# A change to a kernel

A Trainium2 kernel in raw Bass for eight cores. Each change is traced through the code before it is run; then its result is given, and at the end why.

## The reference

~~~python
import numpy as np
import jax
import jax.numpy as jnp
def _softmax(x, axis=-1):
    return jax.nn.softmax(x, axis=axis)
def _gelu(x):
    return jax.nn.gelu(x, approximate=True)
def _silu(x):
    return jax.nn.silu(x)
def _sigmoid(x):
    return jax.nn.sigmoid(x)
def _layernorm(x, axis=-1, eps=1e-5):
    m = jnp.mean(x, axis=axis, keepdims=True)
    v = jnp.var(x, axis=axis, keepdims=True)
    return (x - m) / jnp.sqrt(v + eps)
def _scatter_add(tgt, idx, src, axis=0):
    return tgt.at[idx].add(src)
def _segment_sum(src, seg, n):
    return jax.ops.segment_sum(src, seg, n)
kernel_name = 'mk_seq_postln_d1_jaxref_1024_14341f'
def setup_inputs(seed: int = 0):
    np.random.seed(seed)
    _w = jnp.asarray
    def _L0_attn_setup():
        import jax, jax.numpy as jnp
        import numpy as np
        B, S, H = (2, 8192, 1024)
        NUM_HEADS = 16
        HEAD_DIM = H // NUM_HEADS
        KERNEL = 7
        DILATION = 1
        SCALE = 1.0 / np.sqrt(HEAD_DIM)
        key = jax.random.key(seed)
        ks = jax.random.split(key, 9)
        init = 0.02
        return {'hidden_states': jax.random.normal(ks[0], (B, S, H), dtype=jnp.float32), 'w_q': jax.random.normal(ks[1], (H, H), dtype=jnp.float32) * init, 'b_q': jnp.zeros((H,), dtype=jnp.float32), 'w_k': jax.random.normal(ks[2], (H, H), dtype=jnp.float32) * init, 'b_k': jnp.zeros((H,), dtype=jnp.float32), 'w_v': jax.random.normal(ks[3], (H, H), dtype=jnp.float32) * init, 'b_v': jnp.zeros((H,), dtype=jnp.float32), 'w_o': jax.random.normal(ks[4], (H, H), dtype=jnp.float32) * init, 'b_o': jnp.zeros((H,), dtype=jnp.float32)}
    _L0_attn_in = _L0_attn_setup()
    def _L0_ffn_setup():
        import jax, jax.numpy as jnp
        import numpy as np
        B, T, C, E, K = (4, 4096, 1024, 8, 2)
        H = 4 * C
        key = jax.random.key(seed)
        ks = jax.random.split(key, 7)
        s = 0.02
        return {'x': jax.random.normal(ks[0], (B, T, C), jnp.float32), 'gate_w': jax.random.normal(ks[1], (C, E), jnp.float32) * s, 'gate_b': jnp.zeros((E,), jnp.float32), 'w1': jax.random.normal(ks[2], (E, C, H), jnp.float32) * s, 'b1': jnp.zeros((E, H), jnp.float32), 'w2': jax.random.normal(ks[3], (E, H, C), jnp.float32) * s, 'b2': jnp.zeros((E, C), jnp.float32)}
    _L0_ffn_in = _L0_ffn_setup()
    _d = {
        "L0_attn_hidden_states": _L0_attn_in["hidden_states"],
        "L0_attn_w_q": _L0_attn_in["w_q"],
        "L0_attn_b_q": _L0_attn_in["b_q"],
        "L0_attn_w_k": _L0_attn_in["w_k"],
        "L0_attn_b_k": _L0_attn_in["b_k"],
        "L0_attn_w_v": _L0_attn_in["w_v"],
        "L0_attn_b_v": _L0_attn_in["b_v"],
        "L0_attn_w_o": _L0_attn_in["w_o"],
        "L0_attn_b_o": _L0_attn_in["b_o"],
        "L0_ffn_gate_w": _L0_ffn_in["gate_w"],
        "L0_ffn_gate_b": _L0_ffn_in["gate_b"],
        "L0_ffn_w1": _L0_ffn_in["w1"],
        "L0_ffn_b1": _L0_ffn_in["b1"],
        "L0_ffn_w2": _L0_ffn_in["w2"],
        "L0_ffn_b2": _L0_ffn_in["b2"],
    }
    _x0 = _d["L0_attn_hidden_states"]
    _d["L0_attn_hidden_states"] = jax.random.normal(jax.random.fold_in(jax.random.key(seed), 1), (2, 8192, 1024), dtype=_x0.dtype)
    del _x0
    return _d
def reference(L0_attn_hidden_states, L0_attn_w_q, L0_attn_b_q, L0_attn_w_k, L0_attn_b_k, L0_attn_w_v, L0_attn_b_v, L0_attn_w_o, L0_attn_b_o, L0_ffn_gate_w, L0_ffn_gate_b, L0_ffn_w1, L0_ffn_b1, L0_ffn_w2, L0_ffn_b2):
    def _L0_attn_ref(hidden_states, w_q, b_q, w_k, b_k, w_v, b_v, w_o, b_o):
        import jax, jax.numpy as jnp
        import numpy as np
        B, S, H = (2, 8192, 1024)
        NUM_HEADS = 16
        HEAD_DIM = H // NUM_HEADS
        KERNEL = 7
        DILATION = 1
        SCALE = 1.0 / np.sqrt(HEAD_DIM)
        b, s, h = hidden_states.shape
        q = hidden_states @ w_q + b_q
        k = hidden_states @ w_k + b_k
        v = hidden_states @ w_v + b_v
        q = q.reshape(b, s, NUM_HEADS, HEAD_DIM).transpose(0, 2, 1, 3)
        k = k.reshape(b, s, NUM_HEADS, HEAD_DIM).transpose(0, 2, 1, 3)
        v = v.reshape(b, s, NUM_HEADS, HEAD_DIM).transpose(0, 2, 1, 3)
        offsets = (jnp.arange(KERNEL) - KERNEL // 2) * DILATION
        idx = jnp.arange(s)[:, None] + offsets[None, :]
        valid = (idx >= 0) & (idx < s)
        idx_c = jnp.clip(idx, 0, s - 1)
        k_win = k[:, :, idx_c, :]
        v_win = v[:, :, idx_c, :]
        scores = jnp.einsum('bhsd,bhskd->bhsk', q, k_win) * SCALE
        scores = jnp.where(valid[None, None], scores, -jnp.inf)
        attn = jax.nn.softmax(scores, axis=-1)
        out = jnp.einsum('bhsk,bhskd->bhsd', attn, v_win)
        out = out.transpose(0, 2, 1, 3).reshape(b, s, h)
        return out @ w_o + b_o
    def _L0_ffn_ref(x, gate_w, gate_b, w1, b1, w2, b2):
        import jax, jax.numpy as jnp
        import numpy as np
        B, T, C, E, K = (4, 4096, 1024, 8, 2)
        H = 4 * C
        b, t, c = x.shape
        e = gate_w.shape[1]
        xf = x.reshape(-1, c)
        n = xf.shape[0]
        logits = xf @ gate_w + gate_b
        top_w, top_i = jax.lax.top_k(logits, K)
        top_w = jax.nn.softmax(top_w, axis=-1)
        comb = jnp.zeros((n, e), xf.dtype).at[jnp.arange(n)[:, None], top_i].add(top_w)
        out = jnp.zeros_like(xf)
        for ei in range(e):
            h = jax.nn.relu(xf @ w1[ei] + b1[ei])
            y = h @ w2[ei] + b2[ei]
            out = out + comb[:, ei:ei + 1] * y
        return out.reshape(b, t, c)
    x = L0_attn_hidden_states
    x = _layernorm(x + _L0_attn_ref(x, L0_attn_w_q, L0_attn_b_q, L0_attn_w_k, L0_attn_b_k, L0_attn_w_v, L0_attn_b_v, L0_attn_w_o, L0_attn_b_o), axis=-1)
    x = _layernorm(x + _L0_ffn_ref(x, L0_ffn_gate_w, L0_ffn_gate_b, L0_ffn_w1, L0_ffn_b1, L0_ffn_w2, L0_ffn_b2), axis=-1)
    return x
~~~

## The kernel

This version passes the check below. Parts that the changes do not touch are left out, as marked.

~~~python
import numpy as np
from contextlib import ExitStack
import concourse.bass as bass
import concourse.mybir as mybir
from concourse.bass_utils import run_bass_kernel_spmd
from concourse.alu_op_type import AluOpType
F32 = mybir.dt.float32
BF16 = mybir.dt.bfloat16
I32 = mybir.dt.int32
AF = mybir.ActivationFunctionType
AX = mybir.AxisListType
SEQ = 8192
D = 1024
CORE_T = 2048
NE = 8
HF = 4096
NG = 4
# ... lines 18 to 27 left out
CAP = 576
ROWS = 2048
XROWS = NE * ROWS
DMA_SEMS = ("sSET", "sSETp", "sXB0", "sXB1", "sXB2", "sXB3", "sWQA", "sWQB", "sWKA", "sWKB",
# ... lines 32 to 38 stand in the diff
        self.nc = nc
        names = list(DMA_SEMS) + ["sPE", "sACT", "sDVE", "sPL"]
        self.h = {n: stack.enter_context(nc.semaphore(n)) for n in names}
# ... lines 42 to 45 left out
    def op(self, eng, fn, waits=(), inc=None, k=1):
        ev = None
        if inc is not None:
            self.v[inc] += k
            ev = (inc, self.v[inc])
        ws = tuple(w for w in waits if w is not None)
        self.q[eng].append((fn, ws, inc, k))
        return ev
    def flush(self, name):
        q = self.q
        self.q = {e: [] for e in ENGS}
        with self.nc.Block(name) as blk:
            for eng in ENGS:
# ... lines 59 to 61 left out
                def body(engobj, ops=ops, eng=eng):
                    for fn, waits, incname, k in ops:
# ... lines 64 to 72 left out
                            inst.then_inc(self.h[incname], k)
                getattr(blk, _DEC[eng])(body)
        for n in self.v:
# ... lines 76 to 99 stand in the diff
            lambda e: e.dma_start(
                w1b[g][:].rearrange("p (c n) -> p c n", c=8),
                w1_d.ap()[e_i, :, g * GCOLS:(g + 1) * GCOLS].rearrange("(c p) n -> p c n", p=128)),
            waits=[h_ev.get((e_i - 1, g * 8 + 7))], inc="sW1_%d" % g, k=16)
    def load_w2(e_i, g):
        w2_ev[(e_i, g)] = p.op(
            "pool",
            lambda e: e.dma_start(
                w2b[g][:].rearrange("p (c n) -> p c n", c=8),
# ... lines 109 to 156 stand in the diff
        wm = [w1_ev[(e_i, g)]]
        if j >= 2:
            wm.append(relu_ev[(e_i, j - 2)])
        else:
            wm += [xt_ev[(e_i, tt)] for tt in range(TT + 1)]
        for k in range(8):
            for n in range(2):
                last = p.op(
# ... lines 165 to 172 left out
        h_ev[(e_i, j)] = last
        relu_ev[(e_i, j)] = p.op(
            "act",
            lambda e: e.activation(
# ... lines 177 to 189 stand in the diff
            for fs in range(2):
                if t < TT:
                    out = pY[pb][:, fs * 512: fs * 512 + 512]
# ... lines 193 to 196 left out
                last = p.op(
# ... lines 198 to 200 left out
                        w2b[g][:, (j % 8) * D + fs * 512: (j % 8) * D + fs * 512 + 512],
                        start=(j == 0), stop=(j == 31)),
                    waits=w if fs == 0 else (),
# ... lines 204 to 259 stand in the diff
        sb3 = lambda n, s, d: S3.enter_context(nc.sbuf_tensor(name + "_" + n, s, d))
        NB = 4
        xl = [sb3("x%d" % i, [128, D], F32) for i in range(NB)]
# ... lines 263 to 267 left out
        xl_ev, ga_ev, gb_ev, r2_ev, ap_ev, so_ev = ({} for _ in range(6))
        def fetch(t):
            b, par = t % NB, t % 2
            w = [ap_ev.get(t - NB), r2_ev.get(t - NB)]
            xl_ev[t] = p.op("sp", lambda e: e.dma_start(xl[b][:], x1_d.ap()[t * 128: t * 128 + 128, :]),
                            waits=w + [xl_ev.get(t - 2)], inc="sXL%d" % par, k=16)
            ga_ev[t] = p.op("pool", lambda e: e.indirect_dma_start(
                ya[b][:], None, yd_d.ap(),
                bass.IndirectOffsetOnAxis(slot[:, 2 * t: 2 * t + 1], 0)),
                waits=w + [ga_ev.get(t - 2)], inc="sGA%d" % par, k=16)
            gb_ev[t] = p.op("pool", lambda e: e.indirect_dma_start(
                yb[b][:], None, yd_d.ap(),
                bass.IndirectOffsetOnAxis(slot[:, 2 * t + 1: 2 * t + 2], 0)),
                waits=[gb_ev.get(t - 2)], inc="sGB%d" % par, k=16)
        for t in range(3):
            fetch(t)
        for t in range(16):
            b, par, s0 = t % NB, t % 2, (t % NB) * 16
            r1 = p.op("dve", lambda e, b=b, t=t: e.scalar_tensor_tensor(
# ... lines 287 to 297 left out
            ln = p.op("act", lambda e, s0=s0: e.activation(
                st[:, s0 + 14: s0 + 15], st[:, s0 + 13: s0 + 14], AF.Ln, scale=1.0, bias=eps_ap),
                waits=[ag], inc="sACT")
            rs = p.op("act", lambda e, s0=s0: e.activation(
                st[:, s0 + 14: s0 + 15], st[:, s0 + 14: s0 + 15], AF.Exp, scale=-0.5),
                waits=[ln], inc="sACT")
            nm = p.op("dve", lambda e, s0=s0: e.scalar_tensor_tensor(
                st[:, s0 + 15: s0 + 16], st[:, s0 + 12: s0 + 13], -1.0, st[:, s0 + 14: s0 + 15],
                AluOpType.mult, AluOpType.mult), waits=[rs], inc="sDVE")
            ap_ev[t] = p.op("act", lambda e, b=b, par=par, s0=s0: e.activation(
                og[par][:], ya[b][:], AF.Identity, scale=st[:, s0 + 14: s0 + 15],
                bias=st[:, s0 + 15: s0 + 16]), waits=[nm, so_ev.get(t - 2)], inc="sACT")
            if t + 3 < 16:
                fetch(t + 3)
            so_ev[t] = p.op("sp", lambda e, par=par, t=t: e.dma_start(
                out_d.ap()[t * 128: t * 128 + 128, :], og[par][:]),
                waits=[ap_ev[t]], inc="sO%d" % par, k=16)
        p.op("sp", lambda e: e.nop(), waits=[("sO0", p.v["sO0"]), ("sO1", p.v["sO1"])])
# ... lines 316 to 324 stand in the diff
            sb4 = lambda n, s, d: S4.enter_context(nc.sbuf_tensor("g_" + n, s, d))
            ps4 = lambda n, s, d: S4.enter_context(nc.psum_tensor("g_" + n, s, d))
            sem = lambda n: S4.enter_context(nc.semaphore("g" + n))
# ... lines 328 to 334 left out
            b2f = sb4("b2f", [128, D], F32)
            b1 = sb4("b1", [128, 32], F32)
            cur = sb4("cur", [1, 4], I32)
            ys = sb4("ys", [128, D], F32)
# ... lines 339 to 341 left out
            fX, fW, fV, fP, fA, fD, fS, fC, fG = (sem(n) for n in ("X", "W", "V", "P", "A", "D", "S", "C", "G"))
            nc.vector.memset(xs[:], 0.0).then_inc(fD, 1)
            nc.vector.memset(ys[:], 0.0).then_inc(fD, 1)
            nc.sync.wait_ge(fD, 2)
            with nc.Fori(0, XROWS // 128) as z:
                nc.sync.dma_start(xg_d.ap()[bass.ds(z * 128, 128), :], xs[:]).then_inc(fX, 16)
                nc.sync.dma_start(yg_d.ap()[bass.ds(z * 128, 128), :], ys[:]).then_inc(fX, 16)
                nc.sync.wait_ge(fX, 32)
                nc.all_engine_barrier()
                nc.gpsimd.sem_clear(fX)
                nc.all_engine_barrier()
            for t in range(16):
                nc.gpsimd.dma_start(xs[:], v["x1_d"].ap()[t * 128:(t + 1) * 128, :]).then_inc(fG, 16)
                nc.gpsimd.wait_ge(fG, 16 + 48 * t)
                for k in range(2):
                    nc.gpsimd.indirect_dma_start(
                        xg_d.ap(), bass.IndirectOffsetOnAxis(v["slot"][:, 2 * t + k: 2 * t + k + 1], 0),
# ... lines 359 to 368 stand in the diff
            nc.all_engine_barrier()
            with nc.Fori(0, NE) as ex:
                nc.sync.dma_start(cur[0:1, 0:1], cnt_d.ap()[:, bass.ds(ex, 1)]).then_inc(fX, 16)
                nc.sync.wait_ge(fX, 16)
                nc.all_engine_barrier()
                nc.gpsimd.sem_clear(fX)
                nc.all_engine_barrier()
# ... lines 376 to 384 stand in the diff
                        nc.tensor.wait_ge(fX, 48)
                        for c in range(8):
                            tr = nc.tensor.transpose(pT[:, c * 128:(c + 1) * 128], xs[:, c * 128:(c + 1) * 128], id_bf[:])
                        tr.then_inc(fP, 1)
                        nc.scalar.wait_ge(fX, 48)
                        nc.scalar.wait_ge(fP, 1)
                        nc.scalar.copy(xT[:], pT[:]).then_inc(fA, 1)
                        for g in range(NG):
# ... lines 393 to 418 left out
                            for j in range(8):
                                nc.scalar.activation(
                                    hb[:, j * 128:(j + 1) * 128], pHg[:, j * 128:(j + 1) * 128], AF.Relu,
                                    bias=b1[:, g * 8 + j:g * 8 + j + 1], scale=1.0).then_inc(fA, 1)
# ... lines 423 to 444 left out
class Attn:
    def __init__(self, p, v, sb, ps):
# ... lines 447 to 452 left out
        self.pb = [sb("pb%d" % i, [128, D], BF16) for i in range(2)]
# ... lines 454 to 456 left out
        self.xr = [sb("xr%d" % i, [128, D], F32) for i in range(4)]
# ... lines 458 to 460 left out
        self.sm = [sb("sm%d" % i, [128, 16], F32) for i in range(2)]
        self.st = [sb("st%d" % i, [128, 20], F32) for i in range(4)]
        self.lgs = sb("lgs", [128, 16 * NE], F32)
# ... lines 464 to 470 stand in the diff
        self.pO = ps("pO", [128, 1024], F32)
        self.pj = [ps("pj%d" % i, [128, 512], F32) for i in range(2)]
# ... lines 473 to 479 left out
        self.rt_ev = None
# ... lines 481 to 500 left out
    def load_x(self, n):
        c, i, r, rows = self.tiles[n]
# ... lines 503 to 506 left out
    def x_trans(self, n):
        c, i, r, rows = self.tiles[n]
        b, k = n % 4, self.tr_bank()
        id_bf = self.v["id_bf"]
        for d in range(8):
            ev = self.p.op(
# ... lines 513 to 527 left out
    def qk(self, c, w, j):
# ... lines 529 to 532 left out
        for d in range(8):
            ev = self.p.op(
# ... lines 535 to 641 left out
    def o_trans(self, u):
# ... lines 643 to 660 left out
        src = self.tr[k][:].rearrange("p (d n) -> p d n", d=8)
        dst = self.oT[:].rearrange("p (d n) -> p d n", d=8)
        first = segs[0][0]
        last = segs[-1][0] + segs[-1][2] - 1
# ... lines 665 to 674 left out
    def value_bias(self):
        p, v = self.p, self.v
        for f in range(2):
            k = self.pj_bank()
            for part in range(2):
                for d in range(8):
                    ev = p.op(
# ... lines 682 to 699 left out
    def o_proj(self, t):
        p = self.p
        b, st = t % 4, self.st[t % 4]
        xr = self.xr[b]
# ... lines 704 to 706 left out
        for f in range(2):
            k = self.pj_bank()
            for d in range(8):
                ev = p.op(
# ... lines 711 to 716 left out
            a = self.pj_free[k] = p.op(
                "dve", lambda e, f=f, k=k: e.tensor_add(xr[:, f * 512: f * 512 + 512], self.pj[k][:],
                                                        xr[:, f * 512: f * 512 + 512]),
                waits=[ev, self.xa_ev[t]], inc="sDVE")
            bn.append(p.op("dve", lambda e, f=f: e.bn_stats(st[:, f * 6: f * 6 + 6],
                                                            xr[:, f * 512: f * 512 + 512]),
                           waits=[a, self.ap_ev.get(t - 4)], inc="sDVE"))
        self.bn_ev[t] = bn[1]
    def norm(self, t, cast):
        p = self.p
        b, st = t % 4, self.st[t % 4]
        xr = self.xr[b]
        ag = p.op("dve", lambda e: e.bn_aggr(st[:, 12:14], st[:, 0:12]), waits=[self.bn_ev[t]], inc="sDVE")
        ln = p.op("act", lambda e: e.activation(st[:, 14:15], st[:, 13:14], AF.Ln, scale=1.0, bias=self.v["eps"]),
                  waits=[ag], inc="sACT")
        rs = p.op("act", lambda e: e.activation(st[:, 14:15], st[:, 14:15], AF.Exp, scale=-0.5),
                  waits=[ln], inc="sACT")
        nm = p.op("dve", lambda e: e.scalar_tensor_tensor(
            st[:, 15:16], st[:, 12:13], -1.0, st[:, 14:15], AluOpType.mult, AluOpType.mult),
            waits=[rs], inc="sDVE")
# ... lines 737 to 745 stand in the diff
            inc="sDVE" if cast == "dve" else "sPL")
    def gate(self, t):
        p = self.p
        k = self.tr_bank()
        for d in range(8):
            ev = p.op(
# ... lines 752 to 757 left out
        self.x1_ev[t] = self.tr_free[k] = p.op(
            "act", lambda e, k=k: e.copy(x1T[:], self.tr[k][:]), waits=[ev, self.g_pe.get(t - 2)], inc="sACT")
    def logits(self, t):
# ... lines 761 to 763 left out
        for d in range(8):
            ev = p.op(
# ... lines 766 to 774 left out
    def route_masks(self, t0, n):
        p = self.p
        dv = lambda fn, w: p.op("dve", fn, waits=w, inc="sDVE")
# ... lines 778 to 780 left out
        rs = [self.rs[:, i * 4: i * 4 + n] for i in range(6)]
# ... lines 782 to 791 left out
        e = dv(lambda e: e.scalar_tensor_tensor(rw[2], rw[1], self.v["neg"], lg, AluOpType.mult, AluOpType.add), [e])
# ... lines 793 to 816 left out
    def route_slots(self, t0, n):
        p = self.p
        dv = lambda fn, w: p.op("dve", fn, waits=w, inc="sDVE")
        g3 = lambda ap: ap.rearrange("p (g e) -> p g e", e=NE)
        rw = [g3(self.rw[:, i * 32: i * 32 + n * NE]) for i in range(8)]
        rs = [self.rs[:, i * 4: i * 4 + n] for i in range(6)]
        sl = self.v["slot"][:].rearrange("p (t k) -> p t k", k=2)
# ... lines 824 to 827 left out
        s_ev = dv(lambda e: e.reduce_max(sl[:, t0:t0 + n, 1], rw[7], axis=AX.X), [e, f])
        for t in range(t0, t0 + n):
            for q in range(2):
                self.sc_ev[t] = p.op(
# ... lines 832 to 835 left out
                    waits=[s_ev, self.cb_ev[t], self.v["z_done"][0]], inc="sSC%d" % (t % 8), k=16)
        for g in range(n):
            self.ms_ev = dv(lambda e, g=g: e.tensor_add(self.msum[:], self.msum[:],
                                                        self.msk[:, (t0 + g) * NE:(t0 + g + 1) * NE]),
                            [self.rp_ev, self.ms_ev])
        d_ev = dv(lambda e: e.tensor_sub(rs[2], rs[1], rs[0]), [self.mk_ev])
        x_ev = p.op("act", lambda e: e.activation(rs[3], rs[2], AF.Exp), waits=[d_ev], inc="sACT")
# ... lines 843 to 853 stand in the diff
                 waits=[ev, self.rt_ev], inc="sDVE")
        p.op("dve", lambda e: e.tensor_copy(cnts[:, 0:8], self.rw[:, 0:8]), waits=[f], inc="sDVE")
# ... lines 856 to 867 stand in the diff
    wA = v["wA"]
    def load_w(key, i, src, sem, c0, c1):
        w_ev[key] = p.op("pool", lambda e: e.dma_start(
            wA[i][:].rearrange("p (c n) -> p c n", c=8)[:, :, c0:c1],
            src.ap().rearrange("(c p) n -> p c n", p=128)[:, :, c0:c1]), inc=sem, k=16)
    a.ms_ev = p.op("dve", lambda e: e.tensor_scalar(a.msum[:], v["consts"][:, 12:20], 1.0 / 128, None, AluOpType.mult),
                   waits=[v["ev_setup"]], inc="sDVE")
    a.rt_ev = None
# ... lines 876 to 902 left out
    for c, w0, s0, s1 in ((1, 1, 0, 2), (2, 0, 3, 6), (3, 0, 7, 10), (4, 0, 11, 14)):
# ... lines 904 to 981 left out
    p.op("pool", lambda e: e.nop(), waits=[("sSC%d" % i, p.v["sSC%d" % i]) for i in range(8)])
    p.op("sp", lambda e: e.nop(), waits=[("sX1S%d" % i, p.v["sX1S%d" % i]) for i in range(4)])
    p.flush("attention")
def zero_lists(p, v, waits):
    z = p.op("dve", lambda e: e.memset(v["zz"][:], 0.0), inc="sDVE")
    for ex in range(NE):
        zdst = v["xg_d"].ap()[ex * ROWS: ex * ROWS + CAP, :].rearrange("r n -> (r n)").rearrange(
            "(p r c) -> p r c", p=128, c=512)
        ev = p.op("sp", lambda e, zdst=zdst: e.dma_start(
# ... lines 991 to 996 stand in the diff
    wq_d = nc.dram_tensor("wq", [D, D], F32, kind="ExternalInput")
    wk_d = nc.dram_tensor("wk", [D, D], F32, kind="ExternalInput")
    wv_d = nc.dram_tensor("wv", [D, D], F32, kind="ExternalInput")
    wo_d = nc.dram_tensor("wo", [D, D], F32, kind="ExternalInput")
    w1_d = nc.dram_tensor("w1", [NE, D, HF], F32, kind="ExternalInput")
    w2_d = nc.dram_tensor("w2", [NE, HF, D], F32, kind="ExternalInput")
# ... lines 1003 to 1006 left out
    bo_d = nc.dram_tensor("bo", [1, D], F32, kind="ExternalInput")
    gb_d = nc.dram_tensor("gb", [1, NE], F32, kind="ExternalInput")
# ... lines 1009 to 1019 stand in the diff
    with ExitStack() as S0:
# ... lines 1021 to 1034 stand in the diff
            with ExitStack() as SA:
                sb = lambda n, s, d: SA.enter_context(nc.sbuf_tensor("a_" + n, s, d))
                ps = lambda n, s, d: SA.enter_context(nc.psum_tensor("a_" + n, s, d))
# ... lines 1038 to 1051 left out
                for dst, src in ((id_bf[:], ident_d.ap()), (gwb[:], gw_d.ap()), (rt[:], rt_d.ap())):
                    ev_setup_p = p.op("pool", lambda e, dst=dst, src=src: e.dma_start(dst, src),
                                      inc="sSETp", k=16)
# ... lines 1055 to 1060 stand in the diff
                e2 = p.op("dve", lambda e: e.tensor_sub(bvr[:], bv[:], r8(bvw[0])[:, :, 0]), waits=[e1], inc="sDVE")
                bvw_ev = p.op("dve", lambda e: e.tensor_copy(r8(bvw[1]), bc8(bvr[:])), waits=[e2], inc="sDVE")
# ... lines 1063 to 1069 stand in the diff
    return nc
def _make_masks(chunk):
    i = np.arange(128)[:, None]
# ... lines 1073 to 1075 left out
    last = band & ((w <= 60) | (i < 64)) if chunk == 3 else band
    return np.concatenate([np.where(m, 0.0, NEG) for m in (first, band, last)], axis=1).astype(np.float32)
def kernel(L0_attn_hidden_states, L0_attn_w_q, L0_attn_b_q, L0_attn_w_k, L0_attn_b_k,
           L0_attn_w_v, L0_attn_b_v, L0_attn_w_o, L0_attn_b_o, L0_ffn_gate_w,
           L0_ffn_gate_b, L0_ffn_w1, L0_ffn_b1, L0_ffn_w2, L0_ffn_b2):
    f32 = np.float32
    arr = lambda a: np.ascontiguousarray(np.asarray(a, dtype=f32))
    x = arr(L0_attn_hidden_states).reshape(16384, D)
# ... lines 1084 to 1090 stand in the diff
    consts[:, 12:20] = np.arange(8) * float(ROWS)
    rt = np.ones((128, 256), dtype=f32)
    rt[:, 0:128] = np.triu(rt[:, 0:128], 1)
# ... lines 1094 to 1102 left out
    for c in range(8):
        batch, chunk = c // 4, c % 4
        r0 = batch * SEQ + chunk * CORE_T
# ... lines 1106 to 1119 left out
~~~

## The check

Each version is built for the chip and then run in the instruction-level simulator with its race detector on. The run must end, and the outputs must be finite and agree with the reference within bounds. A version can fail by a data race, a semaphore race, a deadlock, NaN or inf, wrong values, a read of memory that it has not written, or a refusal by the build. The simulator fills memory that was never written with NaN and refuses most reads of bytes that still belong to an earlier tile. The race detector takes semaphore waits and drains, with what follows from them, as order. Queue order serves between TensorE's matmuls and transposes, except in the row-tile case below; on another engine it does not order a compute instruction's write after an earlier compute instruction's read, whatever the distance. It also counts as data races, when nothing orders them, two engines on one PSUM bank and 32-partition quadrant, reads included; two matmuls from different row tiles of one tiling mode into one bank and quadrant; and two Pool instructions in which different Q7 cores both read or both write the same 16 partitions, the cores being counted from each operand's start partition. A wait on an engine's compute instruction covers its earlier compute instructions. Most reads of SBUF or PSUM bytes last written under another tensor's name are refused, padding included.

## Change 1, to the kernel above

~~~diff
--- before.py
+++ after.py
@@ -32,7 +32,8 @@
             "sWV", "sWO", "sXR0", "sXR1", "sXR2", "sXR3", "sZ",
             "sX1S0", "sX1S1", "sX1S2", "sX1S3", "sSC0", "sSC1", "sSC2", "sSC3", "sSC4", "sSC5", "sSC6", "sSC7",
             "sW1_0", "sW1_1", "sW1_2", "sW1_3", "sW2_0", "sW2_1", "sW2_2", "sW2_3",
-            "sXG", "sB2", "sYS0", "sYS1", "sXL0", "sXL1", "sGA0", "sGA1", "sGB0", "sGB1",
+            "sXG", "sB2", "sYS0", "sYS1", "sYS2", "sYS3", "sYS4", "sG0", "sG1", "sG2", "sG3", "sG4",
+            "sLI", "sLS", "sLL", "sXL0", "sXL1", "sGA0", "sGA1", "sGB0", "sGB1",
             "sO0", "sO1")
 class Prog:
     def __init__(self, nc, stack):
@@ -76,24 +77,35 @@
             if n not in DMA_SEMS:
                 self.floor[n] = self.v[n]
 def emit_experts(nc, p, S2, v, w1_ev):
-    w1_d, w2_d, b2_d, xg_d, yd_d = v["w1_d"], v["w2_d"], v["b2_d"], v["xg_d"], v["yd_d"]
-    id_bf, b1pc = v["id_bf"], v["b1pc"]
+    w1_d, w2_d, b2_d, xg_d, out_d, l_d = v["w1_d"], v["w2_d"], v["b2_d"], v["xg_d"], v["out_d"], v["l_d"]
+    id_bf, b1pc, eps = v["id_bf"], v["b1pc"], v["eps"]
     HC = CAP // 2
     sb2 = lambda n, s, d: S2.enter_context(nc.sbuf_tensor("m_" + n, s, d))
     ps2 = lambda n, s, d: S2.enter_context(nc.psum_tensor("m_" + n, s, d))
+    TT = CAP // 128
+    REM = CAP - TT * 128
     w1b = v["wA"]
     w2b = [sb2("w2b%d" % i, [128, 8 * D], BF16) for i in range(NG)]
     hT = sb2("hT", [128, 32 * CAP], BF16)
-    xgs = sb2("xgs", [128, 5 * D], BF16)
+    xgs = sb2("xgs", [128, TT * D + 512], BF16)
     xgT = sb2("xgT", [128, 8 * CAP], BF16)
-    ysb = [sb2("ysb%d" % i, [128, D], F32) for i in range(2)]
+    zb = [sb2("z%d" % i, [128, D if i < TT else 512], F32) for i in range(TT + 1)]
     b2f = sb2("b2f", [128, D], F32)
-    b2h = sb2("b2h", [128, 512], F32)
+    lst = sb2("lst", [128, NE * (TT + 1) * 4], I32)
+    oms = sb2("oms", [128, NE * (TT + 1)], F32)
+    rix = sb2("rix", [128, NE], I32)
+    fst = sb2("fst", [128, (TT + 1) * 20], F32)
     pH = [ps2("pH%d" % i, [128, 1024], F32) for i in range(2)]
     pY = [ps2("pY%d" % i, [128, 1024], F32) for i in range(2)]
-    TT = CAP // 128
-    REM = CAP - TT * 128
-    w2_ev, h_ev, relu_ev, y_ev, xg_ev, xt_ev, ev_ev, st_ev, b2_ev, tr_ev = ({} for _ in range(10))
+    lst4 = lst[:].rearrange("p (e t n) -> p e t n", e=NE, t=TT + 1)
+    lsf4 = lst[:].bitcast(F32).rearrange("p (e t n) -> p e t n", e=NE, t=TT + 1)
+    w2_ev, h_ev, relu_ev, y_ev, xg_ev, xt_ev, b2_ev, tr_ev = ({} for _ in range(8))
+    g_ev, mix_ev, z_ev, ms_ev, ap_ev, st_ev = ({} for _ in range(6))
+    limits = {}
+    def limit(e, n):
+        if n not in limits:
+            limits[n] = e.to_reg(n)
+        return limits[n]
     def load_w1(e_i, g):
         w1_ev[(e_i, g)] = p.op(
             "pool",
@@ -109,48 +121,131 @@
                 w2_d.ap()[e_i, g * GCOLS:(g + 1) * GCOLS, :].rearrange("(c p) n -> p c n", p=128)),
             waits=[y_ev.get((e_i - 1, TT, g))], inc="sW2_%d" % g, k=16)
     def load_xg(e_i):
-        prev = [tr_ev.get((e_i - 1, TT))]
         p.op("sp",
              lambda e: e.dma_start(
                  xgs[:, 0:TT * D].rearrange("p (t n) -> p t n", t=TT),
                  xg_d.ap()[e_i * ROWS: e_i * ROWS + TT * 128, :].rearrange("(t p) n -> p t n", p=128)),
-             waits=prev, inc="sXG", k=16)
-        xg_ev[e_i] = p.op(
-            "sp",
-            lambda e: e.dma_start(
-                xgs[0:REM, TT * D:(TT + 1) * D],
-                xg_d.ap()[e_i * ROWS + TT * 128: e_i * ROWS + CAP, :]),
-            waits=(), inc="sXG", k=16)
+             waits=[tr_ev.get((e_i - 1, TT))], inc="sXG", k=16)
+        for h in range(2):
+            xg_ev[e_i] = p.op(
+                "sp",
+                lambda e, h=h: e.dma_start(
+                    xgs[h * 64: h * 64 + REM, TT * D: TT * D + 512],
+                    xg_d.ap()[e_i * ROWS + TT * 128: e_i * ROWS + CAP, h * 512: h * 512 + 512]),
+                waits=(), inc="sXG", k=16)
     def load_b2(e_i):
-        pv = [ev_ev.get((e_i - 1, TT))]
-        row = b2_d.ap()[e_i:e_i + 1, :]
-        p.op("sp", lambda e: e.dma_start(b2f[:], row.to_broadcast([128, D])),
-             waits=pv, inc="sB2", k=16)
-        for q in range(2):
-            b2_ev[e_i] = p.op(
-                "sp",
-                lambda e, q=q: e.dma_start(b2h[q * 64:(q + 1) * 64, :],
-                                           row[:, q * 512:(q + 1) * 512].to_broadcast([64, 512])),
-                waits=(), inc="sB2", k=16)
+        b2_ev[e_i] = p.op("sp", lambda e: e.dma_start(b2f[:], b2_d.ap()[e_i:e_i + 1, :].to_broadcast([128, D])),
+                          waits=[mix_ev.get((e_i - 1, i)) for i in (TT, TT - 1)], inc="sB2", k=16)
+    def scatter_lists():
+        for t in range(16):
+            for k in range(2):
+                ev = p.op("pool", lambda e, t=t, k=k: e.indirect_dma_start(
+                    l_d.ap(), bass.IndirectOffsetOnAxis(v["slot"][:, 2 * t + k: 2 * t + k + 1], 0),
+                    v["rec"][:, (2 * t + k) * 4: (2 * t + k) * 4 + 4], None),
+                    waits=[("sLI", p.v["sLI"])], inc="sLS", k=16)
+        return ev
+    def load_lists(scattered):
+        for e_i in range(NE):
+            p.op("sp", lambda e, e_i=e_i: e.dma_start(
+                lst4[:, e_i, 0:TT, :],
+                l_d.ap()[e_i * ROWS: e_i * ROWS + TT * 128, :].rearrange("(t p) n -> p t n", p=128)),
+                waits=[scattered], inc="sLL", k=16)
+            for h in range(2):
+                ev = p.op("sp", lambda e, e_i=e_i, h=h: e.dma_start(
+                    lst4[h * 64: h * 64 + REM, e_i, TT, :],
+                    l_d.ap()[e_i * ROWS + TT * 128: e_i * ROWS + CAP, :]), waits=(), inc="sLL", k=16)
+        o = p.op("dve", lambda e: e.tensor_scalar(
+            oms[:].rearrange("p (e t) -> p e t", e=NE), lsf4[:, :, :, 2], -1.0, 1.0, AluOpType.mult, AluOpType.add),
+            waits=[ev], inc="sDVE")
+        r = p.op("dve", lambda e: e.tensor_scalar(
+            rix[:], lst4[:, :, TT, 0], 2.0, v["half"], AluOpType.mult, AluOpType.add),
+            waits=[ev], inc="sDVE")
+        return [ev, r, o]
+    def index(e_i, t):
+        if t < TT:
+            return out_d.ap(), lst4[:, e_i, t, 0:1], CORE_T - 1
+        return out_d.ap().rearrange("r (h n) -> (r h) n", h=2), rix[:, e_i: e_i + 1], 2 * CORE_T - 1
+    def fetch(e_i, t):
+        src, ix, top = index(e_i, t)
+        g_ev[(e_i, t)] = p.op(
+            "pool", lambda e: e.indirect_dma_start(
+                zb[t][:], None, src, bass.IndirectOffsetOnAxis(ix, 0), bounds_check=limit(e, top), oob_is_err=False),
+            waits=lists + [st_ev.get((e_i - 1, i)) for i in range(TT + 1)], inc="sG%d" % t, k=16)
+    def store(e_i, t):
+        dst, ix, top = index(e_i, t)
+        st_ev[(e_i, t)] = p.op(
+            "pool", lambda e: e.indirect_dma_start(
+                dst, bass.IndirectOffsetOnAxis(ix, 0), zb[t][:], None, bounds_check=limit(e, top), oob_is_err=False),
+            waits=[ap_ev[(e_i, t)]], inc="sYS%d" % t, k=16)
+    def mix(e_i, t):
+        z = zb[t]
+        parts = [(0, 128, 0, D)] if t < TT else [(h * 64, h * 64 + 64, h * 512, h * 512 + 512) for h in range(2)]
+        for r0, r1, c0, c1 in parts:
+            w = lsf4[r0:r1, e_i, t, 1:2]
+            mix_ev[(e_i, t)] = p.op(
+                "dve", lambda e, w=w, r0=r0, r1=r1, c0=c0, c1=c1: e.scalar_tensor_tensor(
+                    z[r0:r1, 0:c1 - c0], b2f[r0:r1, c0:c1], w, z[r0:r1, 0:c1 - c0], AluOpType.mult, AluOpType.add),
+                waits=[g_ev[(e_i, t)], b2_ev[e_i]], inc="sDVE")
+    def add_y(e_i, t):
+        z, pb, n = zb[t], pY[t % 2], D if t < TT else 512
+        c = lambda i, k=1, r0=0, r1=128: fst[r0:r1, t * 20 + i: t * 20 + i + k]
+        w, s = lsf4[:, e_i, t, 1:2], lsf4[:, e_i, t, 2:3]
+        dv = lambda fn, waits: p.op("dve", fn, waits=waits, inc="sDVE")
+        a = z_ev[(e_i, t)] = dv(lambda e: e.scalar_tensor_tensor(z[:], pb[:, 0:n], w, z[:], AluOpType.mult, AluOpType.add),
+                                [y_ev[(e_i, t, NG - 1)], mix_ev[(e_i, t)]])
+        for q in range(n // 512):
+            b = dv(lambda e, q=q: e.bn_stats(c(6 * q, 6), z[:, q * 512: q * 512 + 512]),
+                   [a, ap_ev.get((e_i - 1, t))])
+        m = dv(lambda e: e.bn_aggr(c(12, 2), c(0, 6 * (n // 512))), [b])
+        if t < TT:
+            ms_ev[(e_i, t)] = dv(lambda e: e.scalar_tensor_tensor(
+                c(16), c(12), -1.0, s, AluOpType.mult, AluOpType.mult), [m])
+        else:
+            x1 = dv(lambda e: e.tensor_copy(c(6, 2, 0, 64), c(12, 2, 64, 128)), [m])
+            x2 = dv(lambda e: e.tensor_copy(c(6, 2, 64, 128), c(12, 2, 0, 64)), [m])
+            s2 = dv(lambda e: e.tensor_add(c(8, 2), c(12, 2), c(6, 2)), [x1, x2])
+            d1 = dv(lambda e: e.tensor_sub(c(10), c(12), c(6)), [x1, x2])
+            d2 = dv(lambda e: e.scalar_tensor_tensor(c(11), c(10), 0.5, c(10), AluOpType.mult, AluOpType.mult), [d1])
+            dv(lambda e: e.tensor_add(c(13), c(9), c(11)), [s2, d2])
+            ms_ev[(e_i, t)] = dv(lambda e: e.scalar_tensor_tensor(
+                c(16), c(8), -0.5, s, AluOpType.mult, AluOpType.mult), [s2])
+    def finish(e_i, t):
+        z = zb[t]
+        c = lambda i: fst[:, t * 20 + i: t * 20 + i + 1]
+        s, o = lsf4[:, e_i, t, 2:3], oms[:, e_i * (TT + 1) + t: e_i * (TT + 1) + t + 1]
+        ac = lambda fn, waits: p.op("act", fn, waits=waits, inc="sACT")
+        l = ac(lambda e: e.activation(c(14), c(13), AF.Ln, scale=1.0 if t < TT else 0.5, bias=eps), [ms_ev[(e_i, t)]])
+        r = ac(lambda e: e.activation(c(14), c(14), AF.Exp, scale=-0.5), [l])
+        k = ac(lambda e: e.activation(c(15), c(14), AF.Identity, scale=s, bias=o), [r])
+        b = ac(lambda e: e.activation(c(17), c(16), AF.Identity, scale=c(15)), [k])
+        ap_ev[(e_i, t)] = ac(lambda e: e.activation(z[:], z[:], AF.Identity, scale=c(15), bias=c(17)), [b])
     def gather_T(e_i, tt):
         rows = 128 if tt < TT else REM
-        bank = pH[tt % 2][:, 0:512].bitcast(BF16)
+        bank = pH[tt % 2][:].bitcast(BF16)
         wt = [xg_ev[e_i], xt_ev.get((e_i, tt - 2))]
         if tt < 2:
             wt += [relu_ev.get((e_i - 1, 30 + tt)), h_ev.get((e_i - 1, 31))]
         for c in range(8):
+            if tt < TT:
+                src, idn, o = xgs[:, tt * D + c * 128: tt * D + c * 128 + 128], id_bf[:], c * 128
+            else:
+                h = c // 4
+                src = xgs[h * 64: h * 64 + 64, TT * D + (c % 4) * 128: TT * D + (c % 4) * 128 + 128]
+                idn = id_bf[h * 64: h * 64 + 64, h * 64: h * 64 + 64]
+                o = h * D + (c % 4) * 128
             last = p.op(
                 "pe",
-                lambda e, c=c: e.transpose(bank[:, c * 128: c * 128 + rows],
-                                           xgs[0:rows, tt * D + c * 128: tt * D + c * 128 + 128],
-                                           id_bf[0:rows, 0:rows]),
+                lambda e, src=src, idn=idn, o=o: e.transpose(bank[:, o: o + rows], src, idn),
                 waits=wt if c == 0 else (), inc="sPE" if c == 7 else None)
         tr_ev[(e_i, tt)] = last
+        dst = xgT[:].rearrange("p (c n) -> p c n", c=8)[:, :, tt * 128: tt * 128 + rows]
+        if tt < TT:
+            got = bank[:, 0:D].rearrange("p (c n) -> p c n", c=8)
+        else:
+            dst = dst.rearrange("p (h c) n -> p h c n", h=2)
+            got = bank.rearrange("p (h c n) -> p h c n", h=2, c=8)[:, :, 0:4, 0:rows]
         xt_ev[(e_i, tt)] = p.op(
-            "dve",
-            lambda e: e.tensor_copy(
-                xgT[:].rearrange("p (c n) -> p c n", c=8)[:, :, tt * 128: tt * 128 + rows],
-                bank.rearrange("p (c n) -> p c n", c=8)[:, :, 0:rows]),
+            "dve", lambda e: e.tensor_copy(dst, got),
             waits=[last, h_ev.get((e_i - 1, 31))], inc="sDVE")
     def up(e_i, j):
         g, b = j // 8, j % 2
@@ -177,13 +272,11 @@
                 hT[:, j * CAP:(j + 1) * CAP].rearrange("p (n c) -> p n c", n=2),
                 pH[b][:].rearrange("p (n c) -> p n c", n=2)[:, :, 0:HC],
                 AF.Relu, bias=b1pc[:, e_i * 32 + j: e_i * 32 + j + 1], scale=1.0),
-            waits=[last, y_ev.get((e_i - 1, TT, 3))], inc="sACT")
+            waits=[last, y_ev.get((e_i - 1, TT, NG - 1))], inc="sACT")
     def down(e_i, t):
         pb = t % 2
-        n_ev = 5 * e_i + t
-        ys = n_ev % 2
         wm = [relu_ev[(e_i, 31)],
-              ev_ev.get((e_i, t - 2)) if t >= 2 else ev_ev.get((e_i - 1, TT if t == 0 else TT - 1))]
+              z_ev.get((e_i, t - 2)) if t >= 2 else z_ev.get((e_i - 1, TT if t == 0 else TT - 1))]
         for j in range(32):
             g = j // 8
             w = (wm if j == 0 else []) + ([w2_ev[(e_i, g)]] if j % 8 == 0 else [])
@@ -204,56 +297,55 @@
                     inc="sPE" if (fs == 1 and j % 8 == 7) else None)
             if j % 8 == 7:
                 y_ev[(e_i, t, g)] = last
-        wd = [last, b2_ev[e_i], st_ev.get(n_ev - 2)]
-        if t < TT:
-            ev_ev[(e_i, t)] = p.op(
-                "dve",
-                lambda e: e.tensor_add(ysb[ys][:], pY[pb][:], b2f[:]),
-                waits=wd, inc="sDVE")
-            st_ev[n_ev] = p.op(
-                "sp",
-                lambda e: e.dma_start(
-                    yd_d.ap()[e_i * CAP + t * 128: e_i * CAP + t * 128 + 128, :], ysb[ys][:]),
-                waits=[ev_ev[(e_i, t)]], inc="sYS%d" % ys, k=16)
-        else:
-            ev_ev[(e_i, t)] = p.op(
-                "dve",
-                lambda e: e.tensor_add(ysb[ys][:, 0:512], pY[pb][:, 0:512], b2h[:]),
-                waits=wd, inc="sDVE")
-            for q in range(2):
-                st_ev[n_ev] = p.op(
-                    "sp",
-                    lambda e, q=q: e.dma_start(
-                        yd_d.ap()[e_i * CAP + TT * 128:(e_i + 1) * CAP, q * 512:(q + 1) * 512],
-                        ysb[ys][q * 64:(q + 1) * 64, 0:512]),
-                    waits=[ev_ev[(e_i, t)]], inc="sYS%d" % ys, k=16)
     load_xg(0)
     load_b2(0)
     for g in range(NG):
         if (0, g) not in w1_ev:
             load_w1(0, g)
-    for g in range(NG):
-        load_w2(0, g)
     for tt in range(TT + 1):
         gather_T(0, tt)
+    lists = None
     for e_i in range(NE):
         nxt = e_i + 1 < NE
         if nxt:
             load_xg(e_i + 1)
         for j in range(32):
             up(e_i, j)
-        if nxt:
-            for g in range(NG):
-                load_w1(e_i + 1, g)
+            if j == 3:
+                if e_i == 0:
+                    scattered = scatter_lists()
+                    load_w2(0, 0)
+                    load_w2(0, 1)
+                    lists = load_lists(scattered)
+                else:
+                    finish(e_i - 1, TT)
+                    store(e_i - 1, TT)
+                    load_w2(e_i, 1)
+                for t in range(TT + 1):
+                    fetch(e_i, t)
+                load_w2(e_i, 2)
+                load_w2(e_i, 3)
+            if nxt and j % 8 == 7:
+                load_w1(e_i + 1, j // 8)
         for t in range(TT + 1):
+            mix(e_i, t)
+        for t in range(TT):
             down(e_i, t)
+            add_y(e_i, t)
+            finish(e_i, t)
+            store(e_i, t)
             if nxt:
                 gather_T(e_i + 1, t)
         if nxt:
             load_b2(e_i + 1)
-            for g in range(NG):
-                load_w2(e_i + 1, g)
-    p.op("sp", lambda e: e.nop(), waits=[("sYS0", p.v["sYS0"]), ("sYS1", p.v["sYS1"])])
+        down(e_i, TT)
+        add_y(e_i, TT)
+        if nxt:
+            gather_T(e_i + 1, TT)
+            load_w2(e_i + 1, 0)
+    finish(NE - 1, TT)
+    store(NE - 1, TT)
+    p.op("pool", lambda e: e.nop(), waits=[("sYS%d" % i, p.v["sYS%d" % i]) for i in range(TT + 1)])
     p.flush("experts")
 def emit_combine(nc, p, x1_d, yd_d, out_d, slot, cw, scr, consts, name):
     with ExitStack() as S3:
@@ -316,9 +408,8 @@
         p.flush(name)
 def emit_general(nc, p, v):
     w1_d, w2_d, b2_d, b1_d = v["w1_d"], v["w2_d"], v["b2_d"], v["b1pc_d"]
-    xg_d, yd_d, yg_d, cnts, id_bf, cnt_d = (v[n] for n in ("xg_d", "yd_d", "yg_d", "cnts", "id_bf", "cnt_d"))
+    xg_d, yg_d, cnts, id_bf, cnt_d = (v[n] for n in ("xg_d", "yg_d", "cnts", "id_bf", "cnt_d"))
     why = "a count of at most ROWS tokens"
-    base = CAP // 128 * 128
     most = nc.values_load(cnts[0:1, 8:9], min_val=0, max_val=ROWS, skip_runtime_bounds_check_because=why)
     with nc.If(most > CAP):
         with ExitStack() as S4:
@@ -359,10 +450,7 @@
                         xs[:], None).then_inc(fG, 16)
                 nc.gpsimd.wait_ge(fG, 48 + 48 * t)
             nc.sync.dma_start(cnt_d.ap(), cnts[0:1, 0:NE]).then_inc(fX, 16)
-            for e_i in range(NE):
-                nc.sync.dma_start(yg_d.ap()[e_i * ROWS: e_i * ROWS + CAP, :],
-                                  yd_d.ap()[e_i * CAP:(e_i + 1) * CAP, :]).then_inc(fX, 16)
-            nc.sync.wait_ge(fX, 16 + 16 * NE)
+            nc.sync.wait_ge(fX, 16)
             nc.all_engine_barrier()
             for f in (fX, fD):
                 nc.gpsimd.sem_clear(f)
@@ -376,9 +464,9 @@
                 n_e = nc.values_load(cur[0:1, 0:1], min_val=0, max_val=ROWS,
                                      skip_runtime_bounds_check_because=why)
                 nc.all_engine_barrier()
-                with nc.If(n_e > CAP):
-                    with nc.Fori(0, (ROWS - base) // 128) as i:
-                        r0 = ex * ROWS + i * 128 + base
+                with nc.If(n_e > 0):
+                    with nc.Fori(0, ROWS // 128) as i:
+                        r0 = ex * ROWS + i * 128
                         nc.sync.dma_start(xs[:], xg_d.ap()[bass.ds(r0, 128), :]).then_inc(fX, 16)
                         nc.sync.dma_start(b2f[:], b2_d.ap()[bass.ds(ex, 1), :].to_broadcast([128, D])).then_inc(fX, 16)
                         nc.sync.dma_start(b1[:], b1_d.ap()[:, bass.ds(ex * 32, 32)]).then_inc(fX, 16)
@@ -464,7 +552,6 @@
         self.rw = sb("rw", [128, 8 * 32], F32)
         self.rs = sb("rs", [128, 6 * 4], F32)
         self.rank8 = sb("rank8", [128, 32], F32)
-        self.slf = sb("slf", [128, 32], F32)
         self.msk = sb("msk", [128, 16 * NE], BF16)
         self.msum = sb("msum", [128, NE], BF16)
         self.pS = ps("pS", [128, 1024], F32)
@@ -737,9 +824,10 @@
         self.ap_ev[t] = p.op(
             "act", lambda e: e.activation(xr[:], xr[:], AF.Identity, scale=st[:, 14:15], bias=st[:, 15:16]),
             waits=[nm], inc="sACT")
-        self.xs_ev[t] = p.op(
-            "sp", lambda e: e.dma_start(self.v["x1_d"].ap()[t * 128: t * 128 + 128, :], xr[:]),
-            waits=[self.ap_ev[t]], inc="sX1S%d" % b, k=16)
+        for dst in (self.v["x1_d"], self.v["out_d"]):
+            self.xs_ev[t] = p.op(
+                "sp", lambda e, dst=dst: e.dma_start(dst.ap()[t * 128: t * 128 + 128, :], xr[:]),
+                waits=[self.ap_ev[t]], inc="sX1S%d" % b, k=16)
         self.cb_ev[t] = p.op(
             cast, lambda e: e.tensor_copy(self.x1b[t % 8][:], xr[:]),
             waits=[self.ap_ev[t], self.sc_ev.get(t - 8), self.x1_pe.get(t - 8)],
@@ -843,11 +931,16 @@
         c3 = self.v["cw"][:].rearrange("p (t k) -> p t k", k=2)
         e = dv(lambda e: e.tensor_single_scalar(rs[4], rs[3], 1.0, AluOpType.add), [x_ev])
         c_ev = dv(lambda e: e.reciprocal(c3[:, t0:t0 + n, 0], rs[4]), [e])
-        self.rt_ev = dv(lambda e: e.tensor_mul(c3[:, t0:t0 + n, 1], rs[3], c3[:, t0:t0 + n, 0]), [c_ev])
+        self.rt_ev = c_ev = dv(lambda e: e.tensor_mul(c3[:, t0:t0 + n, 1], rs[3], c3[:, t0:t0 + n, 0]), [c_ev])
+        rec = self.v["rec"][:].bitcast(F32).rearrange("p (t k n) -> p t k n", k=2, n=4)[:, t0:t0 + n]
+        s0, s1 = sl[:, t0:t0 + n, 0], sl[:, t0:t0 + n, 1]
+        dv(lambda e: e.tensor_copy(rec[:, :, :, 1], c3[:, t0:t0 + n]), [c_ev])
+        dv(lambda e: e.tensor_tensor(rec[:, :, 0, 2], s0, s1, AluOpType.is_gt), [s_ev])
+        dv(lambda e: e.tensor_tensor(rec[:, :, 1, 2], s0, s1, AluOpType.is_lt), [s_ev])
     def counts(self):
         p = self.p
         k = self.pj_bank()
-        cnts, cslot = self.v["cnts"], self.v["cslot"]
+        cnts = self.v["cnts"]
         ev = p.op("pe", lambda e: e.matmul(self.pj[k][:, 0:8], self.v["rt"][:, 128:256], self.msum[:],
                                            start=True, stop=True), waits=[self.ms_ev, self.pj_free[k]], inc="sPE")
         f = p.op("dve", lambda e: e.tensor_sub(self.rw[:, 0:8], self.pj[k][:, 0:8], self.v["consts"][:, 12:20]),
@@ -856,12 +949,6 @@
         c = p.op("dve", lambda e: e.reduce_max(self.rs[:, 0:1], self.rw[:, 0:8], axis=AX.X),
                  waits=[f], inc="sDVE")
         p.op("dve", lambda e: e.tensor_copy(cnts[:, 8:9], self.rs[:, 0:1]), waits=[c], inc="sDVE")
-        c = p.op("dve", lambda e: e.scalar_tensor_tensor(
-            self.slf[:], self.rank8[:], float(ROWS - CAP), self.v["slot"][:], AluOpType.mult, AluOpType.add),
-            waits=[self.rt_ev], inc="sDVE")
-        p.op("dve", lambda e: e.tensor_scalar(
-            cslot[:], self.slf[:], -8.0 * (ROWS - CAP), float(NE * CAP - 1),
-            AluOpType.add, AluOpType.min), waits=[c], inc="sDVE")
 def emit_attention(p, v, sb, ps):
     a = Attn(p, v, sb, ps)
     w_ev = v["w_ev"]
@@ -991,6 +1078,15 @@
             zdst, v["zz"][:].unsqueeze(1).to_broadcast([128, CAP * D // 65536, 512])),
             waits=[z] + waits, inc="sZ", k=16)
     v["z_done"].append(ev)
+    f = p.op("dve", lambda e: e.memset(v["far"][:], 1 << 20), inc="sDVE")
+    for ex in range(NE):
+        ev = p.op("sp", lambda e, ex=ex: e.dma_start(
+            v["l_d"].ap()[ex * ROWS: ex * ROWS + 640, :].rearrange("(p r) n -> p (r n)", p=128), v["far"][:]),
+            waits=[f], inc="sLI", k=16)
+    rec = v["rec"][:].rearrange("p (t k n) -> p t k n", k=2, n=4)
+    m = p.op("dve", lambda e: e.memset(v["rec"][:], 0), inc="sDVE")
+    for k in range(2):
+        p.op("dve", lambda e, k=k: e.tensor_copy(rec[:, :, k, 0], v["tokf"]), waits=[m], inc="sDVE")
 def build_nc():
     nc = bass.Bass("TRN2", target_bir_lowering=False)
     xh_d = nc.dram_tensor("xh", [CORE_T + 6, D], F32, kind="ExternalInput")
@@ -1009,11 +1105,11 @@
     b2_d = nc.dram_tensor("b2", [NE, D], F32, kind="ExternalInput")
     rt_d = nc.dram_tensor("rt", [128, 256], F32, kind="ExternalInput")
     masks_d = nc.dram_tensor("masks", [128, 3 * 64], F32, kind="ExternalInput")
-    consts_d = nc.dram_tensor("consts", [128, 24], F32, kind="ExternalInput")
+    consts_d = nc.dram_tensor("consts", [128, 44], F32, kind="ExternalInput")
     ident_d = nc.dram_tensor("ident", [128, 128], F32, kind="ExternalInput")
     out_d = nc.dram_tensor("out", [CORE_T, D], F32, kind="ExternalOutput")
     xg_d = nc.dram_tensor("xg", [XROWS, D], BF16)
-    yd_d = nc.dram_tensor("yd", [NE * CAP, D], F32)
+    l_d = nc.dram_tensor("ld", [XROWS, 4], I32)
     yg_d = nc.dram_tensor("yg", [XROWS, D], F32)
     x1_d = nc.dram_tensor("x1d", [CORE_T, D], F32)
     cnt_d = nc.dram_tensor("cntd", [1, NE], I32)
@@ -1021,14 +1117,14 @@
         sbp = lambda n, s, d: S0.enter_context(nc.sbuf_tensor("s_" + n, s, d))
         p = Prog(nc, S0)
         id_bf = sbp("id_bf", [128, 128], BF16)
-        consts = sbp("consts", [128, 24], F32)
+        consts = sbp("consts", [128, 44], F32)
         b1pc = sbp("b1pc", [128, NE * 32], F32)
         slot = sbp("slot", [128, 32], I32)
-        cslot = sbp("cslot", [128, 32], I32)
+        rec = sbp("rec", [128, 128], I32)
         cw = sbp("cw", [128, 32], F32)
         cnts = sbp("cnts", [128, 16], I32)
         scr = sbp("scr", [128, 16], F32)
-        eps, neg = consts[:, 0:1], consts[:, 1:2]
+        eps, neg, tokf, half = consts[:, 0:1], consts[:, 1:2], consts[:, 24:40], consts[:, 40:41]
         w_ev, w1_ev = {}, {}
         with ExitStack() as SW:
             wA = [SW.enter_context(nc.sbuf_tensor("s_wA%d" % i, [128, 8 * D], BF16)) for i in range(4)]
@@ -1055,6 +1151,7 @@
                 bvr = sb("bvr", [128, 8], F32)
                 bvw = [sb("bvw%d" % i, [128, D], BF16) for i in range(2)]
                 z_done = []
+                far = sb("far", [128, 20], I32)
                 bc8 = lambda ap: ap.unsqueeze(2).to_broadcast([128, 8, 128])
                 r8 = lambda t: t[:].rearrange("p (d n) -> p d n", d=8)
                 e1 = p.op("dve", lambda e: e.tensor_copy(r8(bvw[0]), bc8(bv[:])), waits=[ev_setup], inc="sDVE")
@@ -1063,7 +1160,6 @@
                 emit_attention(p, locals(), sb, ps)
             with ExitStack() as S2:
                 emit_experts(nc, p, S2, locals(), w1_ev)
-        emit_combine(nc, p, x1_d, yd_d, out_d, cslot, cw, scr, consts, "cmb")
         emit_general(nc, p, locals())
         p.op("sp", lambda e: e.nop(), waits=[("sO0", p.v["sO0"]), ("sO1", p.v["sO1"])])
         p.flush("fin")
@@ -1084,7 +1180,9 @@
     gw_r = arr(arr(L0_ffn_gate_w).reshape(8, 128, 8).transpose(1, 0, 2).reshape(128, 64))
     b1_pc = arr(arr(L0_ffn_b1).reshape(8, 32, 128).transpose(2, 0, 1).reshape(128, 256))
     heads = lambda a: arr(a.reshape(-1, 8, 2, 64).transpose(0, 2, 1, 3).reshape(-1, D))
-    consts = np.zeros((128, 24), dtype=f32)
+    consts = np.zeros((128, 44), dtype=f32)
+    consts[:, 24:40] = np.arange(16)[None, :] * 128 + np.arange(128)[:, None]
+    consts[:, 40] = np.arange(128) // 64
     consts[:, 0] = 1e-5
     consts[:, 1] = NEG
     consts[:, 4:12] = 8.0 - np.arange(8)
~~~

### Trace

1. The hunks, in order.
- `DMA_SEMS` gains sYS2-4, sG0-4, sLI, sLS, sLL.
- `emit_experts` drops `ysb`, `b2h`, shrinks `xgs`, adds `zb[0..4]`, `lst`, `oms`, `rix`, `fst`.
- `load_xg` splits the 64-row remainder over partition halves; `load_b2` is one DMA. New: `scatter_lists`, `load_lists`, `fetch`, `store`, `mix`, `add_y`, `finish`. `gather_T` uses both banks of `pH` for tt=4.
- `up`: 3 becomes NG-1.
- `down` waits on `z_ev`; the `yd` stores go; the main loop is reordered.
- `emit_general`: `yd` copy removed, recomputes from row 0.
- `slf` removed. `norm` also stores `xr` to `out_d`.
- `route_slots` fills `rec` fields 1, 2. `counts` loses `cslot`.
- `zero_lists` writes `far` into `l_d` and fills `rec` field 0.
- `consts` widens to 44; `l_d`, `rec`, `far` added; `emit_combine("cmb")` removed.

2. Space in the expert phase, per partition. Removed: `ysb` 8192, `b2h` 2048, `xgs` 1024, `cslot` 128 = 11392. Added: `zb` 4×4096+2048 = 18432, `lst` 640, `oms` 160, `rix` 32, `fst` 400, `rec` 512, `consts` 80 = 20256. Large items: `wA` 65536, `w2b` 65536, `hT` 36864, `xgs` 9216, `xgT` 9216, `b2f` 4096, `zb` 18432 = 208896. Small: 1232 plus persistent 256+176+1024+128+512+128+64+64 = 2352. Total 212480 against 208 KiB = 212992, the usable size that the Trainium skill's page "SBUF — State Buffer" gives. It fits by a few hundred bytes on the printed allocations, before padding.

3. `rec` writers. Memset `m`, then field 0 copies wait `m`. The copies read `tokf` in `consts` with only `waits=[m]`; `e1` waited `ev_setup` on DVE earlier, before `emit_attention`, so the load is covered. `route_slots` writes fields 1, 2 after waits on later sDVE events, which cover `m`. The reads in `scatter_lists` lie in the next block, after `p.flush("attention")`; the flush body is partly left out.

4. `l_d`. Eight `far` DMAs give sLI = 128; every scatter waits `p.v["sLI"]`, the full count. Slots are unique, so the 32 scatters write disjoint rows. `load_lists` waits `scattered` = (sLS, 512), the full count; the DVE ops wait (sLL, 384), also full. Rows read reach 575, rows written reach 639. Empty slots hold 1<<20, above both bounds (2047, and 4095 for `rix` = 2^21+half), so they are skipped. As F32 bits 0x00100000 is a tiny finite weight.

5. Who writes `zb` before `mix(0, t)` reads all its partitions? Only `fetch`, a gather with `oob_is_err=False` that skips empty slots. Mean load is 4096/8 = 512 per expert, so tile 4 (slots 512-575) has empty rows for expert 0, and often tile 3 too. No printed line memsets `zb`. Whether the gather marks skipped rows as written, the Trainium skill does not say. If it does not, `mix(0, 4)` or `mix(0, 3)` reads unwritten bytes or bytes last written under an `a_` tensor's name, which the check refuses. This is a possible fault, met right after the 32 `up` steps of expert 0.

6. `mix` ordering. It waits `g_ev` and `b2_ev`; `fetch` waits all five `st_ev` of the previous expert, each following `ap_ev`. `load_b2(e+1)` waits `mix_ev` of tiles 4 and 3, covering all DVE reads of `b2f`. Both SBUF inputs start at r0. sG and sYS have one DMA in flight each, since `store(e, t)` follows `fetch(e, t)`, which waited the previous store. Within one expert tokens are distinct, so the out_d rows are disjoint. Closed.

7. `gather_T(e, 4)`: pH[0]; h=0 writes bf16 offsets 0-447 (bank 0), h=1 offsets 1024-1471 (bank 1). The two row tiles land in different banks. A row-tile-64 write into bank 1 follows earlier `up` matmuls of a different tiling mode, and it waits through `xt_ev[(e, 2)]`. The copy reads `[:, :, 0:4, 0:64]`, exactly the written columns. `up(e, 0)` waits all `xt_ev`. No conflict remains here.

8. `add_y` for t<4: chain a, b, m, `ms_ev`; `ms_ev` is the last DVE op and covers m, which writes `c(13)`. `finish` waits in a chain. The WAR on `fst` across experts is closed by `ap_ev[(e-1, t)]` on `bn_stats`. `down` waits `z_ev` for pY reuse: (e, t-2), or (e-1, 4) for t=0 and (e-1, 3) for t=1, matching banks 0 and 1.

9. `add_y` for t=4, in DVE order:
- m writes `c(12,2)` = columns 12, 13.
- x1, x2 read 12, 13 and write 6, 7, waiting m.
- s2 reads 12, 13, 6, 7, writes 8, 9.
- d1 writes 10; d2 writes 11.
- `dv(tensor_add(c(13), c(9), c(11)), [s2, d2])` writes column 13; its waits cover the earlier reads of 13. Call its event N.
- `ms_ev` writes 16, waits `[s2]`, and is event N+1 on sDVE.

Does `finish`'s Ln read `c(13)` unordered? It waits `ms_ev` = N+1, and the check states that a wait on an engine's compute instruction covers its earlier compute ones. Closed. x1, x2 shift partitions by 64 with single inputs; s2 and d1 take inputs that both start at 0. Variance: (v1+v2 + 0.5·d²)·0.5 = (v1+v2)/2 + d²/4, correct; mean −0.5·(m1+m2)·s, correct.

10. Arithmetic. k = rstd·s + (1−s), bias = −mean·s·k. The larger slot belongs to the later expert, so s=1 there. Output = LN(x1 + Σ w(y+b2)). Matches the reference.

11. Deadlock? Pool at j=3 for e≥1: `store(e-1,4)` needs ACT `finish`, queued after relu(e,3), which needs `up(e,3)` and w1(e,0), issued earlier on pool. `load_w1(e+1,g)` waits `h_ev[(e, 8g+7)]`; later `up`s need only w1(e,·), already issued. `fetch` waits stores ahead of it on the same queue. `gather_T(e+1, 0)` waits `load_xg(e+1)`, which waits `tr_ev[(e,4)]`, past. For e=0, `mix` needs `fetch`, which needs `lists` on DVE queued before it. No cycle.

12. sXG: three DMAs per expert, waited at 48·(e+1); the next set waits transposes that followed that wait. sX1S: two DMAs, `xs_ev` holds the second, full count. The handling of the final `sO` waits is left out.

13. `limit(e, n)` caches `e.to_reg(n)` on the pool engine within one block, used by pool only. `memset(far, 1 << 20)` and `is_gt` on I32 inputs are exact below 2^24.

14. Weighing. No race, deadlock or arithmetic fault was found in the printed lines. Space fits narrowly. The open item is step 5: `zb` rows of empty slots have no printed writer, and `mix(0, 4)` reads them on every schedule with near-certain data. Those rows are never stored, so NaN alone would not reach the output, but the bytes probably lie where attention tensors were written, and such a read is refused. The forecast is a refused read at the first `mix` over a partly empty tile; a pass follows only if the gather counts skipped rows as written.

Verdict before the run: it reads memory that it has not written, or goes out of bounds (chance of passing: 36 in 100).

### Result

The version produced NaN or inf.

~~~text
NonfiniteError: m_z3 has 31744 nan elements, 24.21875%
~~~

## Trying a fix

Step 5 found this fault. The message's `m_z3` is `zb[3]`: 128 × 1024 elements, of which 31744 = 31 × 1024 are NaN, that is 31 whole rows that the gather skipped. `zb` needs finite contents before its first gather.

~~~diff
--- before.py
+++ after.py
@@ -305,4 +305,6 @@
     for tt in range(TT + 1):
         gather_T(0, tt)
+    for z in zb:
+        p.op("dve", lambda e, z=z: e.memset(z[:], 0.0), inc="sDVE")
     lists = None
     for e_i in range(NE):
~~~

The five memsets precede `o` and `r` on the DVE queue, and `fetch` waits for both, so each gather follows its memset. Empty rows then start at zero; their tiny weight and 1 − s near 1 keep them finite, and later experts find finite old rows. No bytes or semaphores are added. What remains are faults past `mix(0, 3)`: stores with skipped rows, the tile 4 statistics, and the overflow path. A pass is likely. Chance of passing: 77 in 100.

The patched version passed the check.

The run confirms that zeroing `zb` once before the first gather removes the NaN, with no later fault; the patched version was not run on a chip. The patch quiets the check and keeps all of the change: `store` never writes the empty rows, so by the code the memsets change no output. Each `fetch` already waited for `o` and `r`, so no wait was added, only five memsets. Whether the run entered the overflow path in `emit_general` is not shown.

## Why change 1 failed

A gather with `oob_is_err=False` writes only the rows whose index is within its bound, while `mix` and `add_y` work on whole tiles. By the check's own statement, memory never written holds NaN. Before the change, `tensor_add` wrote every part of `ysb` that a store then read, so no skipped index could leave a hole in it.

On a chip (not run) the skipped rows of tiles 0 to 3 hold stale data that stays in its own partition, and `store` skips them by the same index; tile 4 pairs partitions p and p+64, both the same slot. By the code, only the checker objects.

The trace in hindsight. The trace reached the cause, but the forecast in step 14 and the verdict named the wrong kind of failure: a refused read, where the run reported NaN. Step 14's reason for it, that attention tensors had probably been written there, brought no refusal. Step 5 decided it: no memset of `zb`, and the gather skips empty slots. Step 14 reasoned that "NaN alone would not reach the output", which is true of the output, but passed over the check of the buffer itself, where the simulator reported the NaN. Its "first `mix` over a partly empty tile" fits the tile that the message names. Steps 3 and 12 rested partly on left-out lines. The pass of the patched version, which adds no allocation, agrees with step 2 that the space suffices.

To carry over. When a change adds a gather with `oob_is_err=False` into a new SBUF buffer that is then computed on across all partitions, check that some line initialises the skipped rows and that the gather waits on it. The simulator reports NaN in the buffer even when those rows never reach an output.
